# A change to a kernel

A Trainium2 kernel in raw Bass. Each change is traced through the code before it is run; then its result is given, and at the end why.

## The inputs

From the reference program:

~~~python
kernel_name = 'mk_gps_d1_gnn_r8_0c1124'
~~~

The reference program's inputs, by name, type and shape:

~~~text
x: float32 [2500, 512]
src: int32 [80000]
dst: int32 [80000]
L0_gnn_W_e: float32 [8, 512, 64]
L0_gnn_W_r: float32 [8, 512, 64]
L0_gnn_a: float32 [8, 320]
L0_mix_W_in: float32 [512, 512]
L0_mix_b_in: float32 [512]
L0_mix_Wq: float32 [64, 32]
L0_mix_Wk: float32 [64, 32]
L0_mix_Wv: float32 [64, 64]
L0_mix_W_out: float32 [512, 512]
L0_mix_b_out: float32 [512]
L0_ffn_gate_w: float32 [8, 512]
L0_ffn_w1: float32 [8, 256, 512]
L0_ffn_w2: float32 [8, 512, 256]
L0_ffn_w3: float32 [8, 256, 512]
L0_ffn_sw1: float32 [256, 512]
L0_ffn_sw2: float32 [512, 256]
~~~

## The kernel

This version passes the check below. Parts that the changes do not touch are left out, as marked.

~~~python
import concourse.bass as bass
from concourse import mybir
from contextlib import ExitStack
F32 = mybir.dt.float32
BF16 = mybir.dt.bfloat16
I32 = mybir.dt.int32
ALU = mybir.AluOpType
ACT = mybir.ActivationFunctionType
AX = mybir.AxisListType
N, E, F, HEADS, D = 2500, 80000, 512, 8, 64
SLICE, EXPERTS, INNER = 32, 8, 256
P = 128
L = 125
NB = N // L
KF = F // P
GROUP = 2
GE = GROUP * P
CHUNKS = P // HEADS
STRIP = P // KF
MAX_GROUPS = (E + NB * (GE - 1)) // GE
PIECE_GROUPS = -(-MAX_GROUPS // CHUNKS)
GROUPS = PIECE_GROUPS * CHUNKS
ST = GROUPS * GROUP
EP = ST * P
PIECE = EP // CHUNKS
PT = PIECE // P
ROW_BITS = P.bit_length() - 1
ROW_SETS = -(-E // (P * P))
SORT_BITS = ROW_BITS * 2 + (ROW_SETS - 1).bit_length()
LANE_AFTER = [m % 2 for m in range(SORT_BITS - ROW_BITS)]
EDGE_COLS = E // P
V_SETS = 3
V_ROWS = GROUPS // V_SETS
# ... lines 34 to 40 stand in the diff
PARTS = 3
PART_LOADS = 4
EW = F + HEADS
BIG = 1e38
SMALLEST = 1e-15
def linker(eng, sem, base=0):
    count = [0]
    def link(ins):
        count[0] += 1
        ins.then_inc(sem, 1)
        eng.wait_ge(sem, base + count[0])
    link.count = count
# ... lines 53 to 55 left out
        self.reg, self.scale, self.offset = reg, scale, offset
# ... lines 57 to 65 left out
def DS(start, size):
    return bass.ds(start.value() if isinstance(start, Count) else start, size)
def at_least(eng, sem, value):
    if isinstance(value, Count):
        eng.wait_ge(sem, value.value())
    elif not isinstance(value, int) or value > 0:
        eng.wait_ge(sem, value)
def in_turns(eng, turns, steps, bufs):
    last = max(behind for behind, _ in steps)
    assert last <= bufs
    for n in range(2 * bufs):
        for behind, step in steps:
            if n >= behind:
                step(n - behind, (n - behind) % bufs, (n - behind) // bufs)
    with eng.Fori(2, turns) as t:
        for q in range(bufs):
            for behind, step in steps:
                step(Count(t, bufs, q - behind), (q - behind) % bufs, Count(t, 1, (q - behind) // bufs))
    for n in range(turns * bufs, turns * bufs + last):
        for behind, step in steps:
            if n - behind < turns * bufs:
                step(n - behind, (n - behind) % bufs, (n - behind) // bufs)
# ... lines 88 to 91 left out
        "ident": sb("ident", [P, P], F32), "identb": sb("ident_bf", [P, P], BF16),
# ... lines 93 to 96 left out
def clear_semaphores(nc, sems):
    with nc.Block() as block:
        @block.gpsimd
        def _(pool):
# ... lines 101 to 107 stand in the diff
            return ctx.enter_context(nc.sbuf_tensor(name, shape, dt))
        def ps(name, shape):
            return ctx.enter_context(nc.psum_tensor(name, shape, F32))
        sems = []
        def sem(name):
            sems.append(ctx.enter_context(nc.semaphore(name)))
            return sems[-1]
        taken = [0]
        def of_space(size, dt=F32):
            taken[0] += size
            part = space[:, taken[0] - size:taken[0]]
# ... lines 119 to 124 left out
        WIDE = ROW_SETS * P
# ... lines 126 to 134 left out
        merged_i = early[0:V_ROWS, 0:V_SETS * GE].bitcast(I32).rearrange("p (c x) -> p c x", c=V_SETS)
        key_i, source_i = (early[:, V_SETS * GE + h * ST:V_SETS * GE + (h + 1) * ST].bitcast(I32) for h in range(2))
        source = early[:, V_SETS * GE + 2 * ST:V_SETS * GE + 3 * ST]
        ids_begin = V_SETS * GE + 3 * ST
        local_b = early[0:V_ROWS, ids_begin:ids_begin + V_SETS * GE // 2].bitcast(BF16).rearrange("p (c x) -> p c x", c=V_SETS)
        row_of = of_space(ST).rearrange("p (v j) -> p v j", j=GROUP)
        row_parts = [of_space(PARTS * EW // 2)[0:L, :].bitcast(BF16).rearrange("p (s c) -> p s c", s=PARTS) for h in range(2)]
        late = sb("sort_rows", [P, KF * F])
# ... lines 143 to 149 stand in the diff
        qt_all, kt_all = sb("qt_all", [P, 2, N]), sb("kt_all", [P, 2, N])
        flat_q, flat_k = (one[:, :, :].rearrange("p g n -> p (g n)") for one in (qt_all, kt_all))
        w_in_t = flat_q[:, 0:KF * F].rearrange("p (c f) -> p c f", c=KF)
        w_in = flat_k[:, 0:KF * F].rearrange("p (k f) -> p k f", k=KF)
        product = [one[:, KF * F:2 * KF * F].rearrange("p (k h d) -> p k h d", k=KF, h=HEADS) for one in (flat_q, flat_k)]
# ... lines 155 to 184 left out
        ends = sb("list_ends", [1, 2], I32)
# ... lines 186 to 188 left out
        iotas_ready, consts_ready, ends_set, edges_in, zeroed = (sem(n) for n in ("iotas_ready", "consts_ready", "ends_set", "edges_in", "zeroed"))
        w_in_in, mix_in, w_r_in, w_e_in, a_in, w_out_in = (sem(n) for n in ("w_in_in", "mix_in", "w_r_in", "w_e_in", "a_in", "w_out_in"))
        X_PARTS = 4
# ... lines 192 to 197 left out
        pick_set, keys_picked, map_done, merged_out = (sem(n) for n in ("pick_set", "keys_picked", "map_done", "merged_out"))
# ... lines 199 to 208 left out
        block = block_ctx.enter_context(nc.Block())
# ... lines 210 to 220 left out
        def _(sp):
            sp.dma_start(src_i, a["src"].rearrange("(p t) -> p t", t=EDGE_COLS)).then_inc(edges_in, 16)
            sp.dma_start(dst_i, a["dst"].rearrange("(p t) -> p t", t=EDGE_COLS)).then_inc(edges_in, 16)
            x_rows = a["x"].rearrange("(t p) f -> p t f", p=L)
            for i in range(X_PARTS):
# ... lines 226 to 233 stand in the diff
                sp.wait_ge(u_set, t + 1)
                sp.dma_start(tab_v[cols(t), :], row_v[t % 2][0:L, :]).then_inc(rows_out[t % 2], 16)
# ... lines 236 to 242 stand in the diff
                sp.wait_ge(rows_out[h], 48 * (NB // 2))
            sp.wait_ge(qk_done, NB)
            sp.wait_ge(merged_out, 64)
            per = NB // PART_LOADS
            for i in range(PART_LOADS):
                sp.dma_start(parts[:, i * per:(i + 1) * per, :, :].rearrange("p b s c -> p b (s c)"),
                             tab_parts[i * per * L:(i + 1) * per * L, :].rearrange("(b p) c -> p b c", p=L)).then_inc(parts_in, 16)
            sp.wait_ge(parts_in, 16 * PART_LOADS)
        @block.gpsimd
        def _(pool):
            g_ = nc.gpsimd
            g_.memset(wqk2[:, :], 0.0)
            g_.memset(wv2[:, :], 0.0).then_inc(zeroed, 1)
            g_.iota(row[:, :], pattern=[[1, P]], base=0, channel_multiplier=0, allow_small_or_imprecise_dtypes=True).then_inc(iotas_ready, 1)
            g_.iota(col[:, :], pattern=[[1, 1]], base=0, channel_multiplier=1, allow_small_or_imprecise_dtypes=True).then_inc(iotas_ready, 1)
            g_.memset(ones[:, :], 1.0).then_inc(consts_ready, 1)
            g_.memset(eps[:, :], 1e-5)
            g_.iota(parity_i[:, :], pattern=[[1, 1]], base=0, channel_multiplier=1).then_inc(iotas_ready, 1)
            g_.iota(row_iota[:, :], pattern=[[P, ROW_SETS]], base=0, channel_multiplier=1, allow_small_or_imprecise_dtypes=True).then_inc(iotas_ready, 1)
            g_.iota(v_iota[:, :], pattern=[[V_ROWS, V_SETS]], base=0, channel_multiplier=1, allow_small_or_imprecise_dtypes=True).then_inc(iotas_ready, 1)
# ... lines 263 to 269 stand in the diff
            g_.tensor_scalar(half_prd, a_row[:, :, 4, :], 0.5, None, ALU.mult).then_inc(square_link, 1)
            pool.wait_ge(fold_kept, 2)
            pool.wait_ge(w_e_in, 16 * KF)
            g_.tensor_tensor(product[0], w_e, a_part(0), ALU.mult).then_inc(product_set, 1)
            g_.tensor_tensor(product[1], w_e, a_part(1), ALU.mult).then_inc(product_set, 1)
            pool.wait_ge(w_r_in, 16 * KF)
            pool.wait_ge(term_set, 1)
            g_.tensor_tensor(product[0], w_r, a_part(2), ALU.mult).then_inc(product_set, 1)
# ... lines 278 to 280 left out
            def square(t):
# ... lines 282 to 285 left out
                g_.tensor_tensor(in_place_order(squares[0:L, t % 2, :]), h_r, h_r, ALU.mult).then_inc(square_link, 1)
                pool.wait_ge(square_link, t + 2)
                flat = squares[0:L, t % 2, :].rearrange("p (h d) -> p h d", h=HEADS)
                g_.tensor_tensor(flat, flat, half_prd[0:L, :, :], ALU.mult).then_inc(squares_set, 1)
            def subtract(t, part):
                if part == 0:
# ... lines 292 to 294 left out
                    g_.tensor_tensor(rest[0:L, t % 2, :], row_v[t % 2][0:L, 0:F], row_parts[t % 2][:, 0, 0:F], ALU.subtract).then_inc(rest1_set, 1)
                else:
                    pool.wait_ge(part1_set, t + 1)
                    g_.tensor_tensor(rest[0:L, t % 2, :], rest[0:L, t % 2, :], row_parts[t % 2][:, 1, 0:F], ALU.subtract).then_inc(rest2_set, 1)
# ... lines 299 to 305 left out
        def _(dve):
# ... lines 307 to 314 left out
            rows = [late[:, h * WIDE:(h + 1) * WIDE] for h in range(2)]
# ... lines 316 to 724 left out
        def _(act):
# ... lines 726 to 752 left out
            def reverse_rows(m):
                sets, at = sets_of(m), m % 2 * ROW_BITS % 2
# ... lines 755 to 757 left out
            def keep_mirror(m):
# ... lines 759 to 763 left out
                else:
                    half = sets_of(m) * P // 2
# ... lines 766 to 782 left out
            def part(t, n):
# ... lines 784 to 796 left out
            for t in range(NB):
# ... lines 798 to 822 left out
                sc.copy(row_s[t % 2][:, :], ps_sq[0:L, 0:2 * HEADS]).then_inc(s_kept, 1)
# ... lines 824 to 838 left out
            size = N // X_PARTS
# ... lines 840 to 843 left out
            for t in range(NB):
# ... lines 845 to 849 left out
                sc.copy(k_rows[t % 2][:, :], (ps_xt, ps_qk)[t % 2][0:L, 0:2 * P]).then_inc(k_kept, 1)
            for g in range(2):
                act.wait_ge(kxn_turned, g + 1)
                sc.copy(kxn_t[:, g, :, :].rearrange("p k n -> p (k n)"), ps_plain[:, g * F:(g + 1) * F]).then_inc(kxn_kept, 1)
            act.wait_ge(kvw_done, 1)
            act.wait_ge(rows_out[0], 48 * (NB // 2))
            act.wait_ge(rows_out[1], 48 * (NB // 2))
            sc.copy(kvw[:, 0, :], ps_hr[:, :])
# ... lines 858 to 867 stand in the diff
    with ExitStack() as ctx:
        def sb(name, shape, dt=F32):
            return ctx.enter_context(nc.sbuf_tensor(name, shape, dt))
        def ps(name, shape, dt=F32):
            return ctx.enter_context(nc.psum_tensor(name, shape, dt))
        def sem(name):
            return ctx.enter_context(nc.semaphore(name))
        def sbs(name, shape, dt=F32):
# ... lines 876 to 884 stand in the diff
        head_i, head_f = sb("head_i", [P, 1], I32), sb("head_f", [P, 1])
        head_sum, head_weight = sb("head_sum", [P, STRIP]), sb("head_weight", [P, KF, STRIP])
# ... lines 887 to 893 stand in the diff
        differed = sem("differed")
        score_kept, score_free = sem("score_kept"), sem("score_free")
        gathered = [sem(f"gathered{h}") for h in range(RING)]
        score_out = [sem(f"score_out{h}") for h in range(BUFS)]
        vectors_in, iota_set, vectors_set, link_s = sem("vectors_in"), sem("head_iota_set"), sem("vectors_set"), sem("score_link")
        block = ctx.enter_context(nc.Block())
        @block.sync
        def _(sp):
            for tile, part in ((a_abs, 3), (prd, 4)):
                for h in range(HEADS):
                    sp.dma_start(tile[h * R:(h + 1) * R, :], a["L0_gnn_a"][h, part * D:(part + 1) * D].rearrange("(c r) -> r c", r=R),
# ... lines 905 to 914 stand in the diff
                    sp.wait_ge(score_kept, t * BUFS + (h + 1))
                    for c in range(KF):
                        sp.dma_start(scores[c * HEADS:(c + 1) * HEADS, DS((BUFS * t + h) * GE, GE)],
                                     score[h][c * STRIP:c * STRIP + HEADS, :]).then_inc(score_out[h], 16)
                for h in range(BUFS):
                    sp.wait_ge(score_out[h], t * (16 * KF) + 16 * KF)
                    sp.sem_inc(score_free, 1)
        @block.gpsimd
        def _(pool):
            nc.gpsimd.iota(head_i[:, :], pattern=[[1, 1]], base=0, channel_multiplier=1).then_inc(iota_set, 1)
# ... lines 925 to 931 stand in the diff
                                                 bass.IndirectOffsetOnAxis(ap=edge["dst"][:, tile:tile + 1], axis=0)).then_inc(gathered[q], 16)
        @block.vector
        def _(dve):
# ... lines 935 to 945 left out
            link(v.scalar_tensor_tensor(prd[:, :], tiny[:, :], SMALLEST, prd[:, :], ALU.mult, ALU.add))
            link(v.reciprocal(corner[:, :], prd[:, :]))
            link(v.scalar_tensor_tensor(corner[:, :], corner[:, :], 2.0, a_abs[:, :], ALU.mult, ALU.mult))
# ... lines 949 to 961 stand in the diff
                at_least(dve, expanded, n * GROUP + (j + 1))
                v.tensor_tensor(w[q % RING][:, j, :].rearrange("p (a b) -> p a b", a=2), rows[q % RING][:, j, :].rearrange("p (a b) -> p a b", a=2),
                                ps_u[j][:, :, 0:HALF], ALU.subtract).then_inc(differed, 1)
            def differ_first(n, q, turn):
                differ(n, q, turn, 0)
# ... lines 967 to 979 stand in the diff
            pe.wait_ge(parts_in, 16 * PART_LOADS)
            block_of = {}
            def expand(n, q, j, b):
                at_least(pe, located, n + 1)
                at_least(pe, differed, n * GROUP + j - 1)
# ... lines 985 to 991 stand in the diff
                expand(n, q, 0, block_of[q])
            def expand_second(n, q, turn):
                expand(n, q, 1, block_of[q])
            def transpose(n, q, turn):
                at_least(pe, differed, n * GROUP + GROUP)
                at_least(pe, abs_set, n)
                for c in range(KF):
                    for j in range(GROUP):
# ... lines 1000 to 1044 stand in the diff
        carries, carry_p = sb("carries", [HEADS, CHUNKS, 2]), sb("carry_p", [P, 2])
        BATCH = 4
        batches = [(i, min(BATCH, PT - i)) for i in range(0, PT, BATCH)]
        STRETCH = 4 * BATCH
# ... lines 1049 to 1054 stand in the diff
        turned, kept = [sem(f"weights_turned{h}") for h in range(2)], [sem(f"weights_kept{h}") for h in range(2)]
        block = ctx.enter_context(nc.Block())
        @block.sync
        def _(sp):
            for k, part in enumerate(score_parts):
                sp.dma_start(part, scores[k * HEADS:(k + 1) * HEADS, :].rearrange("h (c x) -> (h c) x", c=CHUNKS)).then_inc(scores_in[k], 16)
            sp.wait_ge(ends_set, 1)
            sp.dma_start(carry[0:P, :], ends[:, :]).then_inc(ends_out, 16)
            sp.wait_ge(ends_out, 16)
            sp.dma_start(pieces[:, :, :], carry[0:P, :].rearrange("(h c) k -> h c k", c=CHUNKS)).then_inc(pieces_in, 16)
            sp.wait_ge(carries_set, 1)
# ... lines 1066 to 1110 stand in the diff
                act.wait_ge(shifted, n + 1)
                nc.scalar.activation(alpha[:, begin:end], alpha[:, begin:end], ACT.Exp).then_inc(exped, 1)
                for b, (i, size) in enumerate(batches):
                    if begin <= i * P < end:
                        act.wait_ge(turned[b % 2], b // 2 + 1)
                        for x in range(size):
                            ins = nc.scalar.copy(weights[:, :, i + x, :], ps_t[b % 2][:, x, :].rearrange("p (h c) -> p c h", h=HEADS))
# ... lines 1118 to 1123 stand in the diff
                    pe.wait_ge(kept[b % 2], b // 2)
                for x in range(size):
                    ins = nc.tensor.transpose(ps_t[b % 2][:, x, :], alpha[:, (i + x) * P:(i + x + 1) * P], const["ident"][:, :])
                ins.then_inc(turned[b % 2], 1)
def gather_messages(nc, const, edge, group_block, weights, tab_e, sums, denominators):
    row = const["row"]
    BUFS, RING, TURN = 3, 6, 12
    TURNS = GROUPS // TURN
    assert TURNS * TURN == GROUPS and TURN == 2 * RING
    with ExitStack() as ctx:
        def sb(name, shape, dt=F32):
            return ctx.enter_context(nc.sbuf_tensor(name, shape, dt))
        def sem(name):
            return ctx.enter_context(nc.semaphore(name))
        rows = [sb(f"rows_e{q}", [P, GROUP, F]) for q in range(RING)]
# ... lines 1139 to 1142 left out
        PAIR = GROUP * HEADS
# ... lines 1144 to 1147 left out
        messages_set, summed, added = (sem(n) for n in ("messages_set", "e_summed", "e_added"))
        gathered = [sem(f"e_gathered{q}") for q in range(RING)]
        link_s = sem("gather_link")
        tile_weights = weights.rearrange("p c i h -> p (c i) h")
        block = ctx.enter_context(nc.Block())
        @block.gpsimd
        def _(pool):
            for n in range(GROUPS):
                q = n % RING
                if n >= RING:
                    pool.wait_ge(messages_set, n - RING + 1)
                for j in range(GROUP):
                    tile = n * GROUP + j
                    nc.gpsimd.indirect_dma_start(rows[q][:, j, :], None, tab_e,
                                                 bass.IndirectOffsetOnAxis(ap=edge["dst"][:, tile:tile + 1], axis=0)).then_inc(gathered[q], 16)
        @block.vector
        def _(dve):
# ... lines 1165 to 1191 left out
        def _(pe):
            def add_edges(n, q, turn):
                h = q % BUFS
                at_least(pe, messages_set, n + 1)
                at_least(pe, added, n - BUFS + 1)
                for j in range(GROUP):
                    nc.tensor.matmul(ps_sum[h][:, :], onehot[h][:, j, :], messages[h][:, j, :], start=j == 0, stop=j == GROUP - 1)
                    ins = nc.tensor.matmul(ps_den[h][:, 0:HEADS], onehot[h][:, j, :],
                                           tile_weights[:, DS(n * GROUP + j, 1), :].rearrange("p o h -> p (o h)"),
                                           start=j == 0, stop=j == GROUP - 1)
                ins.then_inc(summed, 1)
            in_turns(nc.tensor, TURNS, ((0, add_edges),), TURN)
        @block.scalar
        def _(act):
            act.wait_ge(rows_laid, 1)
            def lay_weights(n, q, turn):
                if q % RING == 0:
                    at_least(act, messages_set, n - RING)
                    nc.scalar.copy(laid[q // RING], tile_weights[:, DS(n * GROUP, RING * GROUP), :].rearrange("p j h -> p (j h)")).then_inc(weights_laid, 1)
            in_turns(nc.scalar, TURNS, ((0, lay_weights),), TURN)
def route_and_share(nc, a, const, ffn, x_sb, sums, denominators, spare, raw_space, idle, tokens, tab_x, tab_r, residual_out):
    ident, tri, ones, row, eps = (const[k] for k in ("ident", "tri", "ones", "row", "eps"))
    IH = INNER // P
    CHUNK = 4
    NC = NB // CHUNK
    STAGED, RAWS = 4, 3
    HG = EXPERTS + INNER
# ... lines 1219 to 1227 left out
    with ExitStack() as ctx:
        def sb(name, shape, dt=F32):
            return ctx.enter_context(nc.sbuf_tensor(name, shape, dt))
        def ps(name, shape):
            return ctx.enter_context(nc.psum_tensor(name, shape, F32))
        def sem(name):
            return ctx.enter_context(nc.semaphore(name))
# ... lines 1235 to 1262 left out
        ids = sb("token_ids", [L, NB], I32)
# ... lines 1264 to 1275 left out
        block = ctx.enter_context(nc.Block())
# ... lines 1277 to 1284 left out
        def _(sp):
            sp.dma_start(gate_rows, a["L0_ffn_gate_w"]).then_inc(s["gate_in"], 16)
            def load(m):
                name, e = MATRICES[m]
                if m >= RAWS:
                    sp.wait_ge(weights_turned, m - RAWS + 1)
                whole = a[name][e, :, :] if name in ("L0_ffn_w1", "L0_ffn_w2", "L0_ffn_w3") else a[name]
                rows = raw[m % RAWS].rearrange("p (k i) -> p k i", k=KF) if wide(m) else raw[m % RAWS].rearrange("p (i f) -> p i f", f=F)
                sp.dma_start(rows, whole.rearrange("(k p) f -> p k f", p=P)).then_inc(loaded[m % RAWS], 16)
            for m in range(RAWS):
                load(m)
            for m in range(RAWS, len(MATRICES)):
                load(m)
        @block.gpsimd
        def _(pool):
            nc.gpsimd.iota(ids[:, :], pattern=[[L, NB]], base=1, channel_multiplier=1)
            nc.gpsimd.iota(tile_iota[:, :], pattern=[[1, TOKEN_TILES]], base=0, channel_multiplier=0, allow_small_or_imprecise_dtypes=True).then_inc(s["iotas"], 1)
            pool.wait_ge(s["iotas"], 1)
            for n in range(NB):
                pool.wait_ge(s["staged_set"], n + 1)
                nc.gpsimd.dma_start(tab_x[n * L:(n + 1) * L, :], staged[n % STAGED]).then_inc(xn2_out[n % STAGED], 16)
            for t in range(NB):
                pool.wait_ge(s["y_added"], t + 1)
                nc.gpsimd.dma_start(tab_r[t * L:(t + 1) * L, :], x_sb[:, t, :]).then_inc(residual_out, 16)
            for q in range(STAGED):
                pool.wait_ge(xn2_out[q], 16 * (NB // STAGED))
# ... lines 1311 to 1562 left out
def run_experts(nc, const, ffn, tokens, tab_x, tab_r, residual_out, out):
    ident = const["ident"]
    LAST = TOKEN_TILES - 1
    with ExitStack() as ctx:
        def sb(name, shape, dt=F32):
            return ctx.enter_context(nc.sbuf_tensor(name, shape, dt))
        def ps(name):
            return ctx.enter_context(nc.psum_tensor(name, [P, F], F32))
        def sem(name):
            return ctx.enter_context(nc.semaphore(name))
        rows, residual = sb("token_rows", [P, F]), sb("residual", [P, F])
# ... lines 1574 to 1578 left out
        block = ctx.enter_context(nc.Block())
        @block.gpsimd
        def _(pool):
# ... lines 1582 to 1596 left out
        def _(dve):
# ... lines 1598 to 1620 left out
        def _(pe):
# ... lines 1622 to 1624 left out
            def turn(t):
# ... lines 1626 to 1664 left out
        def _(act):
# ... lines 1666 to 1668 left out
            def keep_x(t):
                act.wait_ge(s["turned"], t + 2)
                act.wait_ge(s["up_done"], t + 1)
                sc.copy(x_t[:, :, :].rearrange("p k n -> p (k n)"), ps_t[:, :]).then_inc(s["kept"], 1)
            def tanh(t):
                act.wait_ge(s["up_done"], t + 2)
                act.wait_ge(s["hidden_set"], t + 1)
                sc.activation(gate[:, :], ps_up[:, 0:INNER], ACT.Tanh, scale=0.5).then_inc(s["tanh_set"], 1)
            def keep_hidden(t):
                act.wait_ge(s["h_turned"], t + 2)
                act.wait_ge(s["y_done"], t + 1)
                sc.copy(hidden_t[:, :, :].rearrange("p k n -> p (k n)"), ps_h[:, 0:INNER]).then_inc(s["h_kept"], 1)
# ... lines 1681 to 1687 left out
                keep_hidden(t)
            tanh(LAST)
            keep_hidden(LAST)
# ... lines 1691 to 1697 stand in the diff
    tab_x, tab_r = dram("token_rows_in", [N, F]), dram("residual_rows", [N, F])
    scores, carry = dram("scores", [KF * HEADS, EP]), dram("carry", [2 * P, 4])
    with ExitStack() as ctx:
        def sb(name, shape, dt=F32):
            return ctx.enter_context(nc.sbuf_tensor(name, shape, dt))
        def sem(name):
            return ctx.enter_context(nc.semaphore(name))
        const = make_constants(nc, sb)
        edge = {"dst": sb("edge_dst", [P, ST], I32), "local": sb("edge_local", [P, ST])}
        group_block = sb("group_block", [1, GROUPS], I32)
        x_sb = sb("x_sb", [L, NB, F])
        assert NB * PARTS * EW <= 2 * (NB * F + CHUNKS * PT * HEADS)
# ... lines 1710 to 1724 stand in the diff
        idle = [edge["local"][:, :], edge["dst"][:, :].bitcast(F32)]
        tokens = {"expert": sb("token_expert", [1, TOKEN_TILES], I32), "id": sb("token_id", [P, TOKEN_TILES], I32),
                  "place": sb("token_place", [P, TOKEN_TILES], I32)}
        residual_out = sem("residual_out")
        route_and_share(nc, a, const, ffn, x_sb, sums, denominators, sums_space[:, EXPERTS * INNER // P * F:NB * F], weights_space, idle, tokens, tab_x, tab_r, residual_out)
# ... lines 1730 to 1748 left out
~~~

## The check

Each version is built for the chip and then run in the instruction-level simulator with its race detector on. The run must end, and the outputs must be finite and agree with the reference within bounds. A version can fail by a data race, a semaphore race, a deadlock, NaN or inf, wrong values, a read of memory that it has not written, or a refusal by the build. The simulator fills memory that was never written with NaN and refuses most reads of bytes that still belong to an earlier tile. The race detector takes semaphore waits and drains, with what follows from them, as order. Queue order serves between TensorE's matmuls and transposes, except in the row-tile case below; on another engine it does not order a compute instruction's write after an earlier compute instruction's read, whatever the distance. It also counts as data races, when nothing orders them, two engines on one PSUM bank and 32-partition quadrant, reads included; two matmuls from different row tiles of one tiling mode into one bank and quadrant; and two Pool instructions in which different Q7 cores both read or both write the same 16 partitions, the cores being counted from each operand's start partition. A wait on an engine's compute instruction covers its earlier compute instructions. Most reads of SBUF or PSUM bytes last written under another tensor's name are refused, padding included.

## Change 1, to the kernel above

~~~diff
--- before.py
+++ after.py
@@ -34,7 +34,8 @@
 assert EDGE_COLS * P == E and V_ROWS * V_SETS == GROUPS and ROW_SETS == 5
 assert ROW_SETS * P * P >= E + GE
 KEY = 4096
-PAD_RECORD = (KEY - 1) * KEY
+PAD_SOURCE = KEY - 1
+PAD_RECORD = PAD_SOURCE * KEY
 ROUND = 12582912.0
 TOKEN_TILES = (N + EXPERTS * (P - 1)) // P
 R = D // KF
@@ -101,7 +102,7 @@
             first, last = sems[0].num, sems[-1].num
             assert [one.num for one in sems] == list(range(first, last + 1))
             pool.sem_clear(range(first, last + 1))
-def sort_and_project(nc, a, const, edge, group_block, merged, x_sb, space, tab_v, tab_e, tab_parts, parts, parts_in, local_ids):
+def sort_and_project(nc, a, const, edge, group_block, sources, x_sb, space, tab_v, tab_e, tab_parts, parts, parts_in, local_ids):
     ident, ones, eps, row, rowb, identb, tri, col = (const[k] for k in ("ident", "ones", "eps", "row", "rowb", "identb", "tri", "col"))
     with ExitStack() as ctx:
         def sb(name, shape, dt=F32):
@@ -143,7 +144,7 @@
         by_row = [late[:, h * WIDE:(h + 1) * WIDE].rearrange("p (a x) -> p a x", x=P) for h in range(2)]
         upper = late[:, 2 * WIDE:2 * WIDE + WIDE // 2].rearrange("p (a x) -> p a x", x=P // 2)
         block_row = late[:, 5 * WIDE // 2:5 * WIDE // 2 + GROUPS]
-        source_of = late[0:V_ROWS, 0:V_SETS * GE].bitcast(I32).rearrange("p (c x) -> p c x", c=V_SETS)
+        source_of = merged_i
         w_out = late[:, :].rearrange("p (k f) -> p k f", k=KF)
         final = by_row[0]
         w_v = sb("w_v", [P, KF, F])
@@ -226,8 +227,8 @@
                 at = slice(i * TILES_A_PART, (i + 1) * TILES_A_PART)
                 sp.dma_start(x_sb[:, at, :], x_rows[:, at, :]).then_inc(x_in[i], 16)
             sp.wait_ge(ends_set, 1)
-            sp.dma_start(merged[0:1, :], ends[:, 0:1]).then_inc(merged_out, 16)
-            sp.dma_start(merged[EP + 1:EP + 2, :], ends[:, 1:2]).then_inc(merged_out, 16)
+            sp.dma_start(sources[0:1, :], ends[:, 0:1]).then_inc(merged_out, 16)
+            sp.dma_start(sources[EP + 1:EP + 2, :], ends[:, 1:2]).then_inc(merged_out, 16)
             for t in range(NB):
                 sp.wait_ge(he_kept, t + 1)
                 sp.dma_start(tab_e[cols(t), :], row_e[0:L, t % 2, :]).then_inc(rows_out[t % 2], 16)
@@ -236,7 +237,7 @@
                 sp.wait_ge(part2_set, t + 1)
                 sp.dma_start(tab_parts[cols(t), :], row_parts[t % 2].rearrange("p s c -> p (s c)")).then_inc(rows_out[t % 2], 16)
             sp.wait_ge(map_done, 1)
-            sp.dma_start(merged[1:1 + EP, :].rearrange("(c v x) o -> v c (x o)", c=V_SETS, v=V_ROWS), merged_i[:, :, :]).then_inc(merged_out, 16)
+            sp.dma_start(sources[1:1 + EP, :].rearrange("(c v x) o -> v c (x o)", c=V_SETS, v=V_ROWS), source_of[:, :, :]).then_inc(merged_out, 16)
             sp.dma_start(local_ids.rearrange("(c v) x -> v c x", c=V_SETS), local_b[:, :, :]).then_inc(merged_out, 16)
             sp.dma_start(w_out, a["L0_mix_W_out"].rearrange("(k p) f -> p k f", p=P)).then_inc(w_out_in, 16)
             for h in range(2):
@@ -263,7 +264,7 @@
             g_.iota(head_row_i[:, :], pattern=[[1, 1]], base=0, channel_multiplier=1).then_inc(iotas_ready, 1)
             g_.iota(head_col[:, :, :], pattern=[[-2, 2], [1, P // SLICE], [0, SLICE]], base=0, channel_multiplier=0,
                     allow_small_or_imprecise_dtypes=True).then_inc(iotas_ready, 1)
-            g_.memset(ends[:, :], PAD_RECORD).then_inc(ends_set, 1)
+            g_.memset(ends[:, :], PAD_SOURCE).then_inc(ends_set, 1)
             def a_part(i):
                 return a_row[:, :, i, :].unsqueeze(1).broadcast_to([P, KF, HEADS, D])
             pool.wait_ge(a_in, 16)
@@ -858,10 +859,10 @@
             sc.copy(kvw[:, 1, :], ps_he[:, :]).then_inc(kvw_kept, 1)
         block_ctx.close()
         clear_semaphores(nc, sems)
-def score_edges(nc, a, const, edge, group_block, tab_v, parts, parts_in, scores, merged, keys, keys_in, local_ids):
+def score_edges(nc, a, const, edge, group_block, tab_v, parts, parts_in, scores, sources, keys, keys_in, local_ids, node_terms):
     ident, row, col = const["ident"], const["row"], const["col"]
     BUFS, RING, TURN = 3, 6, 12
-    ID_GROUPS, ID_SETS = 3, 4
+    ID_GROUPS, ID_SETS, HOTS, PAIR = 3, 4, 4, 2
     TURNS = GROUPS // TURN
     assert TURNS * TURN == GROUPS and GROUP == 2 and ID_GROUPS * ID_SETS == TURN
     HALF = EW // 2
@@ -876,9 +877,11 @@
             return [sb(f"{name}{h}", shape, dt) for h in range(BUFS)]
         rows = [sb(f"rows_v{q}", [P, GROUP, EW]) for q in range(RING)]
         ids = [sb(f"edge_ids{s}", [L, ID_GROUPS * GE], BF16) for s in range(ID_SETS)]
-        onehot_t = sbs("source_onehot_t", [L, GROUP, P], BF16)
-        w, w_abs = rows, sbs("w_abs", [P, KF, GE])
-        z = sbs("z", [P, KF, GE])
+        distance = [sb(f"id_distance{h}", [L, GE], BF16) for h in range(2)]
+        onehot_t = [sb(f"source_onehot_t{h}", [L, GROUP, P], BF16) for h in range(HOTS)]
+        minus_col, one = sb("minus_col", [P, 1]), sb("one", [P, 1])
+        w, w_abs = rows, [sb(f"w_abs{h}", [P, KF, GE]) for h in range(PAIR)]
+        z = [sb(f"z{h}", [P, KF, GE]) for h in range(PAIR)]
         score = sbs("score", [P, GE])
         a_abs, prd, minus_prd = sb("a_abs", [P, KF]), sb("prd", [P, KF]), sb("minus_prd", [P, KF])
         tiny, corner = sb("tiny", [P, KF]), sb("corner", [P, KF])
@@ -887,7 +890,7 @@
         ps_w = ps("ps_w", [P, KF, GE])
         ps_u = [ps(f"ps_u{j}", [P, 2, 512]) for j in range(GROUP)]
         ps_heads = [ps(f"ps_heads{h}", [P, 512]) for h in range(2)]
-        located = sem("located")
+        distant, located, collected = sem("distant"), sem("located"), sem("collected")
         ids_in = [sem(f"ids_in{s}") for s in range(ID_SETS)]
         expanded, turned, abs_set = sem("expanded"), sem("w_turned"), sem("abs_set")
         z_set, summed = sem("z_set"), sem("summed")
@@ -905,10 +908,10 @@
                                  allow_slow_non_contiguous=True).then_inc(vectors_in, 16)
             for h in range(HEADS):
                 rows_of_head = slice(h * CHUNKS, (h + 1) * CHUNKS)
-                sp.dma_start(keys[rows_of_head, 1:PIECE + 1], merged[1:1 + EP, :].rearrange("(c x) o -> c (x o)", c=CHUNKS)).then_inc(keys_in, 16)
-                sp.dma_start(keys[rows_of_head, 0:1], merged[0:EP, :].rearrange("(c x) o -> c (x o)", c=CHUNKS)[:, 0:1],
+                sp.dma_start(keys[rows_of_head, 1:PIECE + 1], sources[1:1 + EP, :].rearrange("(c x) o -> c (x o)", c=CHUNKS)).then_inc(keys_in, 16)
+                sp.dma_start(keys[rows_of_head, 0:1], sources[0:EP, :].rearrange("(c x) o -> c (x o)", c=CHUNKS)[:, 0:1],
                              allow_slow_non_contiguous=True).then_inc(keys_in, 16)
-                sp.dma_start(keys[rows_of_head, PIECE + 1:PIECE + 2], merged[2:2 + EP, :].rearrange("(c x) o -> c (x o)", c=CHUNKS)[:, PIECE - 1:PIECE],
+                sp.dma_start(keys[rows_of_head, PIECE + 1:PIECE + 2], sources[2:2 + EP, :].rearrange("(c x) o -> c (x o)", c=CHUNKS)[:, PIECE - 1:PIECE],
                              allow_slow_non_contiguous=True).then_inc(keys_in, 16)
             with nc.sync.Fori(0, GROUPS // BUFS) as t:
                 for h in range(BUFS):
@@ -925,7 +928,7 @@
             for n in range(GROUPS):
                 q = n % RING
                 if n >= RING:
-                    pool.wait_ge(summed, n - RING + 1)
+                    pool.wait_ge(collected, n - RING + 1)
                 for j in range(GROUP):
                     tile = n * GROUP + j
                     nc.gpsimd.indirect_dma_start(rows[q][:, j, :], None, tab_v,
@@ -949,13 +952,9 @@
             link(v.tensor_scalar(minus_prd[:, :], prd[:, :], -0.5, None, ALU.mult))
             for c in range(KF):
                 ins = v.tensor_scalar(head_weight[:, c, :], head_sum[:, :], minus_prd[:, c:c + 1], None, ALU.mult)
-            link(ins)
+            v.memset(one[:, :], 1.0)
+            link(v.tensor_scalar(minus_col[:, :], col[:, :], -1.0, None, ALU.mult))
             dve.sem_inc(vectors_set, 1)
-            def locate(n, q, turn):
-                at_least(dve, ids_in[q // ID_GROUPS], turn * 16 + 16)
-                at_least(dve, expanded, (n - BUFS + 1) * GROUP)
-                x = q % ID_GROUPS * GE
-                v.tensor_scalar(onehot_t[q % BUFS][:, :, :].rearrange("p j e -> p (j e)"), ids[q // ID_GROUPS][:, x:x + GE], col[0:L, 0:1], None, ALU.is_equal).then_inc(located, 1)
             def differ(n, q, turn, j):
                 if j == 0:
                     at_least(dve, gathered[q % RING], turn * (32 * GROUP) + 16 * GROUP * (q // RING + 1))
@@ -967,13 +966,13 @@
             def differ_second(n, q, turn):
                 differ(n, q, turn, 1)
             def multiply(n, q, turn):
-                h = q % BUFS
+                h = q % PAIR
                 at_least(dve, abs_set, n + 1)
-                at_least(dve, summed, n - BUFS + 1)
+                at_least(dve, summed, n - PAIR + 1)
                 for c in range(KF):
                     ins = v.scalar_tensor_tensor(z[h][:, c, :], w_abs[h][:, c, :], corner[:, c:c + 1], w_abs[h][:, c, :], ALU.subtract, ALU.mult)
                 ins.then_inc(z_set, 1)
-            in_turns(v, TURNS, ((2, differ_first), (2, differ_second), (4, multiply), (0, locate)), TURN)
+            in_turns(v, TURNS, ((2, differ_first), (2, differ_second), (4, multiply)), TURN)
         @block.tensor
         def _(pe):
             pe.wait_ge(vectors_set, 1)
@@ -985,7 +984,7 @@
                 for half in range(2):
                     for part in range(PARTS):
                         rows_of_part = parts[:, DS(b, 1), part, half * HALF:(half + 1) * HALF].rearrange("p o c -> p (o c)")
-                        ins = nc.tensor.matmul(ps_u[j][:, half, 0:HALF], onehot_t[q % BUFS][:, j, :], rows_of_part, start=part == 0, stop=part == PARTS - 1)
+                        ins = nc.tensor.matmul(ps_u[j][:, half, 0:HALF], onehot_t[q % HOTS][:, j, :], rows_of_part, start=part == 0, stop=part == PARTS - 1)
                 ins.then_inc(expanded, 1)
             def expand_first(n, q, turn):
                 block_of[q] = pe.value_load(group_block[0:1, DS(n, 1)], min_val=0, max_val=NB - 1)
@@ -1000,45 +999,54 @@
                         ins = nc.tensor.transpose(ps_w[:, c, j * P:(j + 1) * P], w[q % RING][:, j, c * P:(c + 1) * P], ident[:, :])
                 ins.then_inc(turned, 1)
             def add_heads(n, q, turn):
-                h = q % BUFS
+                h = q % PAIR
                 at_least(pe, z_set, n + 1)
                 at_least(pe, score_kept, n - 1)
                 for c in range(KF):
                     strip = ps_heads[q % 2][c * STRIP:(c + 1) * STRIP, 0:GE]
                     ins = nc.tensor.matmul(strip, head_weight[:, c, :], z[h][:, c, :], start=True, stop=True)
-                for j in range(GROUP):
-                    strip = ps_heads[q % 2][j * STRIP:j * STRIP + HEADS, j * P:(j + 1) * P]
-                    ins = nc.tensor.matmul(strip, w[q % RING][:, j, F:EW], ident[:, :], start=False, stop=True, skip_group_check=True)
                 ins.then_inc(summed, 1)
             in_turns(nc.tensor, TURNS, ((2, expand_first), (2, expand_second), (5, add_heads), (3, transpose)), TURN)
         @block.scalar
         def _(act):
             sc = nc.scalar
+            act.wait_ge(vectors_set, 1)
             def fetch_ids(n, q, turn):
                 if q % ID_GROUPS == 0:
-                    at_least(act, located, n - TURN + ID_GROUPS)
+                    at_least(act, distant, n - TURN + ID_GROUPS)
                     act.dma_start(ids[q // ID_GROUPS][:, :], local_ids[DS(n, ID_GROUPS), :].rearrange("g x -> (g x)").partition_broadcast(L)).then_inc(ids_in[q // ID_GROUPS], 16)
+            def measure(n, q, turn):
+                at_least(act, ids_in[q // ID_GROUPS], turn * 16 + 16)
+                x = q % ID_GROUPS * GE
+                sc.activation(distance[q % 2][:, :], ids[q // ID_GROUPS][:, x:x + GE], ACT.Abs, bias=minus_col[0:L, 0:1]).then_inc(distant, 1)
+            def locate(n, q, turn):
+                at_least(act, distant, n + 1)
+                at_least(act, expanded, (n - HOTS + 1) * GROUP)
+                sc.activation(onehot_t[q % HOTS][:, :, :].rearrange("p j e -> p (j e)"), distance[q % 2][:, :], ACT.Relu, bias=one[0:L, 0:1], scale=-1.0).then_inc(located, 1)
+            def collect(n, q, turn):
+                sc.copy(node_terms[:, DS(n * GROUP, GROUP), :], w[q % RING][:, :, F:EW]).then_inc(collected, 1)
             def magnitudes(n, q, turn):
-                h = q % BUFS
+                h = q % PAIR
                 at_least(act, turned, n + 1)
-                at_least(act, z_set, n - BUFS + 1)
+                at_least(act, z_set, n - PAIR + 1)
                 sc.activation(w_abs[h][:, :, :], ps_w[:, :, :], ACT.Abs).then_inc(abs_set, 1)
             def keep_scores(n, q, turn):
                 at_least(act, summed, n + 1)
                 at_least(act, score_free, n - BUFS + 1)
                 sc.copy(score[q % BUFS][:, :], ps_heads[q % 2][:, 0:GE]).then_inc(score_kept, 1)
-            in_turns(sc, TURNS, ((9, magnitudes), (0, fetch_ids), (11, keep_scores)), TURN)
-def softmax_weights(nc, const, scores, keys, keys_in, carry, weights, from_left, sums, denominators):
+            in_turns(sc, TURNS, ((9, magnitudes), (0, fetch_ids), (5, measure), (6, locate), (9, collect), (11, keep_scores)), TURN)
+def softmax_weights(nc, const, scores, keys, keys_in, carry, weights, node_terms, sums_space, denominators):
     with ExitStack() as ctx:
         def sb(name, shape, dt=F32):
             return ctx.enter_context(nc.sbuf_tensor(name, shape, dt))
         def sem(name):
             return ctx.enter_context(nc.semaphore(name))
-        reset = sb("reset", [P, PIECE + 1])
-        alpha, from_right, in_last = sb("alpha", [P, PIECE]), sb("from_right", [P, PIECE]), sb("in_last", [P, PIECE], BF16)
-        in_first = keys[:, 0:PIECE].bitcast(F32)
+        reset = keys[:, 0:PIECE + 1].bitcast(F32)
+        alpha, highest, in_first = sb("alpha", [P, PIECE]), sb("highest", [P, PIECE]), sb("in_first", [P, PIECE], BF16)
+        in_last = sums_space[:, PIECE:PIECE + PIECE // 2].bitcast(BF16)
+        from_left = sums_space[:, 0:PIECE]
         lowest = sb("lowest", [P, 1])
-        score_parts = (alpha[:, :], from_right[:, :], from_left, weights.rearrange("p c i h -> p (c i h)"))
+        score_parts = (alpha[:, :], highest[:, :], from_left, weights.rearrange("p c i h -> p (c i h)"))
         ends = sb("ends", [P, 4])
         pieces = sb("pieces", [HEADS, CHUNKS, 4])
         state = sb("state", [HEADS, CHUNKS, 2])
@@ -1049,6 +1057,10 @@
         stretches = [(i * P, min(i + STRETCH, PT) * P) for i in range(0, PT, STRETCH)]
         ps_t = [ctx.enter_context(nc.psum_tensor(f"ps_weight_t{h}", [P, BATCH, P], F32)) for h in range(2)]
         scores_in = [sem(f"scores_in{k}") for k in range(KF)]
+        BANKS = 6
+        ps_terms = [ctx.enter_context(nc.psum_tensor(f"ps_terms{h}", [P, BATCH, P], F32)) for h in range(BANKS)]
+        by_piece = node_terms[:, :, :].rearrange("p (c i) h -> p i h c", c=CHUNKS)
+        terms_turned, terms_added = sem("terms_turned"), sem("terms_added")
         link_s, ends_set, ends_out, pieces_in = sem("softmax_link"), sem("ends_set"), sem("ends_out"), sem("pieces_in")
         carries_set, carries_out, carry_in = sem("carries_set"), sem("carries_out"), sem("carry_in")
         shifted, exped = sem("shifted"), sem("exped")
@@ -1066,45 +1078,55 @@
             sp.dma_start(carry[P:2 * P, 0:2].rearrange("(h c) k -> h c k", c=CHUNKS), carries[:, :, :]).then_inc(carries_out, 16)
             sp.wait_ge(carries_out, 16)
             sp.dma_start(carry_p[:, :], carry[P:2 * P, 0:2]).then_inc(carry_in, 16)
+        @block.gpsimd
+        def _(pool):
+            nc.gpsimd.memset(denominators[:, :, :], 0.0)
+            nc.gpsimd.memset(sums_space[:, PIECE + PIECE // 2:NB * F], 0.0)
+            pool.wait_ge(ends_set, 1)
+            nc.gpsimd.memset(sums_space[:, 0:PIECE], 0.0)
+            pool.wait_ge(shifted, len(stretches))
+            nc.gpsimd.memset(sums_space[:, PIECE:PIECE + PIECE // 2], 0.0)
         @block.vector
         def _(dve):
             v = nc.vector
             link = linker(dve, link_s)
             dve.wait_ge(keys_in, 16 * 3 * HEADS)
             v.memset(lowest[:, :], -BIG)
-            link(v.tensor_scalar(keys[:, :], keys[:, :], KEY.bit_length() - 1, None, ALU.logical_shift_right))
             link(v.tensor_tensor(reset[:, :], keys[:, 1:PIECE + 2], keys[:, 0:PIECE + 1], ALU.not_equal))
             link(v.tensor_scalar(reset[:, :], reset[:, :], -BIG, None, ALU.mult))
             floor = lowest[:, 0:1].broadcast_to([P, PIECE])
-            v.tensor_tensor_scan(in_first, reset[:, 0:PIECE], floor, 0.0, ALU.add, ALU.max)
+            v.tensor_tensor_scan(in_first[:, :], reset[:, 0:PIECE], floor, 0.0, ALU.add, ALU.max)
             link(v.tensor_tensor_scan(in_last[:, ::-1], reset[:, 1:PIECE + 1][:, ::-1], floor, 0.0, ALU.add, ALU.max))
             v.tensor_copy(ends[:, 2:3], in_first[:, PIECE - 1:PIECE])
             v.tensor_copy(ends[:, 3:4], in_last[:, 0:1])
+            dve.wait_ge(scores_in[0], 16)
+            for b, (i, size) in enumerate(batches):
+                at = slice(i * P, (i + size) * P)
+                dve.wait_ge(terms_turned, b + 1)
+                ins = v.tensor_tensor(alpha[:, at], ps_terms[b % BANKS][:, 0:size, :].rearrange("p x e -> p (x e)"), alpha[:, at], ALU.add)
+                ins.then_inc(terms_added, 1)
+            dve.wait_ge(terms_added, len(batches))
             for k in range(1, KF):
-                dve.wait_ge(scores_in[0], 16)
                 dve.wait_ge(scores_in[k], 16)
                 link(v.tensor_tensor(score_parts[0], score_parts[0], score_parts[k], ALU.add))
             link(v.scalar_tensor_tensor(alpha[:, :], alpha[:, :], 0.2, alpha[:, :], ALU.mult, ALU.max))
-            v.tensor_tensor_scan(from_left[:, :], reset[:, 0:PIECE], alpha[:, :], -BIG, ALU.add, ALU.max)
-            link(v.tensor_tensor_scan(from_right[:, ::-1], reset[:, 1:PIECE + 1][:, ::-1], alpha[:, ::-1], -BIG, ALU.add, ALU.max))
+            link(v.tensor_tensor_scan(from_left[:, :], reset[:, 0:PIECE], alpha[:, :], -BIG, ALU.add, ALU.max))
+            link(v.tensor_tensor_scan(highest[:, ::-1], reset[:, 1:PIECE + 1][:, ::-1], from_left[:, ::-1], -BIG, ALU.add, ALU.max))
             v.tensor_copy(ends[:, 0:1], from_left[:, PIECE - 1:PIECE])
-            link(v.tensor_copy(ends[:, 1:2], from_right[:, 0:1]))
+            link(v.tensor_copy(ends[:, 1:2], highest[:, 0:1]))
             dve.sem_inc(ends_set, 1)
-            link(v.tensor_tensor(from_right[:, :], from_left[:, :], from_right[:, :], ALU.max))
             dve.wait_ge(pieces_in, 16)
             v.tensor_tensor_scan(state[:, :, 0], pieces[:, :, 2], pieces[:, :, 0], -BIG, ALU.add, ALU.max)
             v.tensor_tensor_scan(state[:, ::-1, 1], pieces[:, ::-1, 3], pieces[:, ::-1, 1], -BIG, ALU.add, ALU.max)
             link(v.memset(carries[:, :, :], -BIG))
             v.tensor_copy(carries[:, 1:CHUNKS, 0], state[:, 0:CHUNKS - 1, 0])
             v.tensor_copy(carries[:, 0:CHUNKS - 1, 1], state[:, 1:CHUNKS, 1]).then_inc(carries_set, 1)
-            v.memset(denominators[:, :, :], 0.0)
             dve.wait_ge(carry_in, 16)
             for begin, end in stretches:
                 at = slice(begin, end)
-                link(v.scalar_tensor_tensor(from_right[:, at], in_first[:, at], carry_p[:, 0:1], from_right[:, at], ALU.add, ALU.max))
-                link(v.scalar_tensor_tensor(from_right[:, at], in_last[:, at], carry_p[:, 1:2], from_right[:, at], ALU.add, ALU.max))
-                v.tensor_tensor(alpha[:, at], alpha[:, at], from_right[:, at], ALU.subtract).then_inc(shifted, 1)
-            v.memset(sums[:, :, :], 0.0)
+                link(v.scalar_tensor_tensor(highest[:, at], in_first[:, at], carry_p[:, 0:1], highest[:, at], ALU.add, ALU.max))
+                link(v.scalar_tensor_tensor(highest[:, at], in_last[:, at], carry_p[:, 1:2], highest[:, at], ALU.add, ALU.max))
+                v.tensor_tensor(alpha[:, at], alpha[:, at], highest[:, at], ALU.subtract).then_inc(shifted, 1)
         @block.scalar
         def _(act):
             for n, (begin, end) in enumerate(stretches):
@@ -1118,6 +1140,12 @@
                         ins.then_inc(kept[b % 2], 1)
         @block.tensor
         def _(pe):
+            for b, (i, size) in enumerate(batches):
+                if b >= BANKS:
+                    pe.wait_ge(terms_added, b - BANKS + 1)
+                for x in range(size):
+                    ins = nc.tensor.transpose(ps_terms[b % BANKS][:, x, :], by_piece[:, i + x, :, :], const["ident"][:, :])
+                ins.then_inc(terms_turned, 1)
             for b, (i, size) in enumerate(batches):
                 pe.wait_ge(exped, i // STRETCH + 1)
                 if b >= 2:
@@ -1691,7 +1719,7 @@
 def program(nc, a, out):
     def dram(name, shape, dt=F32):
         return nc.dram_tensor(name, shape, dt, kind="Internal").ap()
-    merged = dram("sorted_records", [EP + 2, 1], I32)
+    sources = dram("sorted_sources", [EP + 2, 1], I32)
     local_ids = dram("local_ids", [GROUPS, GE], BF16)
     tab_v, tab_e = dram("target_rows", [N, EW]), dram("message_rows", [N, F])
     tab_parts = dram("source_parts", [N, PARTS * EW], BF16)
@@ -1710,15 +1738,15 @@
         edge_space, denominators = sb("edge_space", [P, NB * F + CHUNKS * PT * HEADS]), sb("denominators", [L, NB, HEADS])
         parts = edge_space[0:L, 0:NB * PARTS * EW // 2].bitcast(BF16).rearrange("p (b s c) -> p b s c", b=NB, s=PARTS)
         parts_in = sem("parts_in")
-        sort_and_project(nc, a, const, edge, group_block, merged, x_sb, edge_space[:, :], tab_v, tab_e, tab_parts, parts, parts_in, local_ids)
+        sort_and_project(nc, a, const, edge, group_block, sources, x_sb, edge_space[:, :], tab_v, tab_e, tab_parts, parts, parts_in, local_ids)
         sums_space = edge_space[:, 0:NB * F]
         weights_space = edge_space[:, NB * F:NB * F + CHUNKS * PT * HEADS]
         weights = weights_space.rearrange("p (c i h) -> p c i h", c=CHUNKS, h=HEADS)
         sums = sums_space[0:L, :].rearrange("p (b f) -> p b f", b=NB)
         keys_in = sem("keys_in")
-        with nc.sbuf_tensor("keys", [P, PIECE + 2], I32) as keys:
-            score_edges(nc, a, const, edge, group_block, tab_v, parts, parts_in, scores, merged, keys, keys_in, local_ids)
-            softmax_weights(nc, const, scores, keys, keys_in, carry, weights, sums_space[:, 0:PIECE], sums, denominators)
+        with nc.sbuf_tensor("keys", [P, PIECE + 2], I32) as keys, nc.sbuf_tensor("node_terms", [P, ST, HEADS], F32) as node_terms:
+            score_edges(nc, a, const, edge, group_block, tab_v, parts, parts_in, scores, sources, keys, keys_in, local_ids, node_terms)
+            softmax_weights(nc, const, scores, keys, keys_in, carry, weights, node_terms, sums_space, denominators)
         gather_messages(nc, const, edge, group_block, weights, tab_e, sums, denominators)
         ffn = {"up": sb("up_t", [P, KF, EXPERTS, 2 * INNER]), "down": sums_space[:, 0:EXPERTS * INNER // P * F].rearrange("p (e i f) -> p e i f", e=EXPERTS, f=F),
                "gate_up": sb("gate_up_t", [P, KF, EXPERTS + INNER]), "shared_down": sb("shared_down_t", [P, INNER // P, F])}
~~~

### Trace

1. Hunks in order.
 - PAD_SOURCE = 4095 is named; PAD_RECORD is the same number.
 - `source_of = merged_i` moves source_of from `late` onto `early`.
 - DRAM `sources` replaces `merged`; `ends` is filled with PAD_SOURCE.
 - score_edges: HOTS = 4 onehot buffers, two `distance` buffers, PAIR = 2 for w_abs and z, new `minus_col` and `one`, new semaphores distant and collected.
 - Pool waits collected instead of summed.
 - DVE loses locate; ACT gains measure, locate, collect.
 - add_heads loses the start=False matmuls.
 - softmax: reset lies over keys, in_last and from_left lie in sums_space, six ps_terms banks are added, Pool does the memsets.
 - `node_terms` [P, ST, 8] is allocated beside keys.

2. Sizes. MAX_GROUPS = (80000+20*255)//256 = 332, PIECE_GROUPS = 21, GROUPS = 336, ST = 672, EP = 86016, PIECE = 5376, PT = 42, NB = 20, TURNS = 28.

3. Does the source table hold the right thing? PAD_RECORD >> 12 = 4095, so the two end values match shifted pads, and softmax drops its shift. The line that computes source_of is left out, as are the readers of merged_i around it; the in-place use cannot be judged. The printed DMA waits `map_done` and reads source_of from `early`, while the w_out load targets `late`, a different tensor.

4. SBUF in score_edges, bytes per partition: edge_space 62464, edge 5376, x_sb 40960, keys 21512, node_terms 21504, rows 24960, ids 6144, w_abs 8192, z 8192, score 3072, onehot 2048, distance 1024, denominators 640, group_block 1344: 207432, plus about 740 of small tiles. The softmax block holds 153800 of shared tiles plus 21504+21504+10752 = 207560, plus about 550. Before the change softmax had reset (21508) where node_terms (21504) now stands, so it was about as large. The constants (about 2.5 KB seen) leave the total near 210.8 KB against about 212,800. The constants are partly left out, but the growth over the passing peak is only some tens of bytes.

5. PSUM. score_edges: ps_w 2 banks, ps_u 4, ps_heads 2, which is 8 as before. softmax: ps_t 2 plus ps_terms 6, each [4,128] fp32 = 2 KiB, which is 8. Both fit.

6. ACT operands. measure computes Abs(id - col), with fp32 bias minus_col[0:L]; locate computes Relu(1 - distance): 1 on equality, 0 otherwise. Ids below 125 and their differences are exact in bf16. DVE writes minus_col and one before `dve.sem_inc(vectors_set, 1)`; the link on the minus_col instruction covers the memset before it. ACT starts with `act.wait_ge(vectors_set, 1)`. Those reads are ordered.

7. ids reuse. fetch_ids(n) at q%3 == 0 waits distant >= n-9, meaning measure(0..n-10) is done; the slot's last reader is measure(n-12+2) = measure(n-10). Covered exactly.

8. distance reuse, the new two-deep ring on ACT. The writer is `sc.activation(distance[q % 2][:, :], ...).then_inc(distant, 1)`, whose only wait is `at_least(act, ids_in[q // ID_GROUPS], turn * 16 + 16)`. The reader is locate, which waits distant >= n+1: the write-to-read direction is ordered. Does anything order measure(n) after the read by locate(n-2)?
 With steps (5, measure), (6, locate), in the prologue:
 - i=5: measure(0) writes distance[0].
 - i=6: measure(1) writes distance[1]; locate(0) waits distant >= 1 and reads distance[0].
 - i=7: magnitudes, collect and keep_scores do not run yet; fetch_ids(7) does nothing since 7%3 = 1; measure(2) waits ids_in[0] >= 16, already met for measure(0), then writes distance[0].
 Between locate(0) and measure(2) on ACT there is no wait on located or on anything following it. ids_in[0] comes from a DMA issued at i=0, before locate(0).

9. Could a steady trip close it through another engine? At trip i, measure(i-5) overwrites what locate(i-7) reads, which was issued in trip i-1. The strongest wait in between is magnitudes(i-9): turned >= i-8. PE issues transpose(i-9) in its trip i-6, after expand(i-8), which waited located >= i-7, so locate(i-8) is complete, one short of locate(i-7). Its abs_set >= i-9 points at magnitudes(i-10), issued at the head of ACT trip i-1, before locate(i-7). keep_scores(i-12) waits summed >= i-11, older still; z_set >= i-10 is older too. Nothing covers the read in the middle trips, nor in the last ones (measure(335) against locate(333), same distances).

10. The check states that outside TensorE queue order does not order a write after an earlier read, whatever the distance. ACT is such an engine, so strict FIFO issue does not help. Step 8 is therefore a write-after-read race on distance[0], on every schedule.

11. Remaining places, briefly. onehot: locate(n) waits expanded >= 2(n-3), so expand(n-4) has read slot n%4; ordered. collect(n) reads w columns 512..519 just after magnitudes(n) waited turned n+1, which follows differed for both halves; Pool reuses the row slot after collected n-5, and collect follows the turned wait that covers the transposes. w_abs: magnitudes(n) waits z_set >= n-1, covering multiply(n-2). z: multiply waits summed >= n-1, covering add_heads(n-2). No cycle shows: each awaited step was issued in an earlier or the same trip.

12. Softmax. by_piece transposes [P, (h c)] into rows h*16+c, matching keys. ps_terms reuse waits terms_added >= b-5, covering b-6. Pool clears 0:5376 after ends_set, which follows the link covering from_left's last read; 5376:8064 is cleared after all `shifted`, whose last instruction follows the in_last read; 8064:10240 is touched by nobody else there. reset overlaps keys with out[i] written at the lower of the two inputs' columns, which an ascending pass gets right. None of this fails.

13. Weighing: the certain fault is the unordered reuse of `distance` on ACT, first met at measure(2) against locate(0). The in-place source_of rests on unseen lines and is only a possibility. The forecast is a data race report.

Verdict before the run: it fails with a data race (chance of passing: 8 in 100).

### Result

The version was refused by the build.

~~~text
AssertionError: matmul: the stationary operand (lhsT) lowers to [[5376, 128], [1, 8], [336, 16]], which must be a [K, M] pattern with exactly one free dimension (got 3 dims including the partition dim); slice or rearrange lhsT so its free dims merge (the compiler back end: "RHS AP can only have one free dimension")
  line 1774, in kernel: program(nc, args, out)
  line 1749, in program: softmax_weights(nc, const, scores, keys, keys_in, carry, weights, node_terms, sums_space, denominators)
  line 1141, in softmax_weights: @block.tensor
  line 1147, in _: ins = nc.tensor.transpose(ps_terms[b % BANKS][:, x, :], by_piece[:, i + x, :, :], const["ident"][:, :])
~~~

## Trying a fix

The message says that the stationary operand of the transpose has three dimensions: [5376, 128], [1, 8], [336, 16]. They come from change 1's `by_piece`. In `node_terms` [P, ST, HEADS] a head is 1 element apart and a piece is PT * HEADS = 42 * 8 = 336 apart, so h and c cannot merge into one step. A matmul takes one free dimension there. The repair must store the terms so that both share a step. With [P, HEADS, ST], heads are 672 = 16 * 42 apart and pieces 42 apart, hence 128 columns of step 42 in the order h * 16 + c. Only the write in `collect` must follow; a repacking copy would need more space. The build stopped before the race of steps 8 to 10 could show. `measure` therefore also needs a wait for `locate(n - 2)`, `located` at n - 1.

~~~diff
--- before.py
+++ after.py
@@ -1018,4 +1018,5 @@
             def measure(n, q, turn):
                 at_least(act, ids_in[q // ID_GROUPS], turn * 16 + 16)
+                at_least(act, located, n - 1)
                 x = q % ID_GROUPS * GE
                 sc.activation(distance[q % 2][:, :], ids[q // ID_GROUPS][:, x:x + GE], ACT.Abs, bias=minus_col[0:L, 0:1]).then_inc(distant, 1)
@@ -1025,5 +1026,5 @@
                 sc.activation(onehot_t[q % HOTS][:, :, :].rearrange("p j e -> p (j e)"), distance[q % 2][:, :], ACT.Relu, bias=one[0:L, 0:1], scale=-1.0).then_inc(located, 1)
             def collect(n, q, turn):
-                sc.copy(node_terms[:, DS(n * GROUP, GROUP), :], w[q % RING][:, :, F:EW]).then_inc(collected, 1)
+                sc.copy(node_terms[:, :, DS(n * GROUP, GROUP)], w[q % RING][:, :, F:EW].rearrange("p j h -> p h j")).then_inc(collected, 1)
             def magnitudes(n, q, turn):
                 h = q % PAIR
@@ -1060,5 +1061,5 @@
         BANKS = 6
         ps_terms = [ctx.enter_context(nc.psum_tensor(f"ps_terms{h}", [P, BATCH, P], F32)) for h in range(BANKS)]
-        by_piece = node_terms[:, :, :].rearrange("p (c i) h -> p i h c", c=CHUNKS)
+        by_piece = node_terms[:, :, :].rearrange("p h t -> p (h t)").rearrange("p (g i) -> p i g", i=PT)
         terms_turned, terms_added = sem("terms_turned"), sem("terms_added")
         link_s, ends_set, ends_out, pieces_in = sem("softmax_link"), sem("ends_set"), sem("ends_out"), sem("pieces_in")
@@ -1145,5 +1146,5 @@
                     pe.wait_ge(terms_added, b - BANKS + 1)
                 for x in range(size):
-                    ins = nc.tensor.transpose(ps_terms[b % BANKS][:, x, :], by_piece[:, i + x, :, :], const["ident"][:, :])
+                    ins = nc.tensor.transpose(ps_terms[b % BANKS][:, x, :], by_piece[:, i + x, :], const["ident"][:, :])
                 ins.then_inc(terms_turned, 1)
             for b, (i, size) in enumerate(batches):
@@ -1745,5 +1746,5 @@
         sums = sums_space[0:L, :].rearrange("p (b f) -> p b f", b=NB)
         keys_in = sem("keys_in")
-        with nc.sbuf_tensor("keys", [P, PIECE + 2], I32) as keys, nc.sbuf_tensor("node_terms", [P, ST, HEADS], F32) as node_terms:
+        with nc.sbuf_tensor("keys", [P, PIECE + 2], I32) as keys, nc.sbuf_tensor("node_terms", [P, HEADS, ST], F32) as node_terms:
             score_edges(nc, a, const, edge, group_block, tab_v, parts, parts_in, scores, sources, keys, keys_in, local_ids, node_terms)
             softmax_weights(nc, const, scores, keys, keys_in, carry, weights, node_terms, sums_space, denominators)
~~~

The stationary operand becomes one free dimension of 128 elements at step 42, and `node_terms` keeps its 21504 bytes per partition. Each `collect` writes eight heads by two tiles, in matching order on both sides. The wait on `located` names `locate(n - 2)`, issued one ACT trip earlier, so it adds no cycle. The remaining risks are the left-out lines around `source_of`, the scans over reused space, and a refusal of the split output slice. A pass is more likely than not. Chance of passing: 77 in 100.

The patched version passed the check.

The run confirms that the new layout builds and that the whole version passes, though it was not run on a chip. The patch cures the refusal by storing the same terms in mergeable order, and gives up no part of the change. The wait in `measure` covers exactly `locate(n - 2)`; no run tested it alone. "a repacking copy would need more space" is false: `sums_space[:, PIECE + PIECE // 2:NB * F]` holds 2176 spare columns until it must be zero, which is room to repack 17 transposes' inputs of 128 columns at a time.

## Why change 1 failed

The rule that decides the case is the build's, stated in its message: a stationary operand keeps exactly one free dimension. The Trainium skill's page "TensorE: Matmul & The Clock Gate" gives a transpose as a matmul with the data as one operand. Before the change the node terms were no stationary view of this kind: `add_heads` took `w[q % RING][:, j, F:EW]`, one dimension of 8 adjacent elements.

On a chip. The build refuses this version, so no program exists and nothing reaches a chip.

The trace in hindsight. Step 12 went wrong. It said "by_piece transposes [P, (h c)] into rows h*16+c, matching keys" and closed on the order of the rows, assuming that h and c form one dimension. Step 6 checked the operands of the new activations, but no step did so for the new transpose. Step 11 also gave a false reason against a cycle, that each awaited step was issued in an earlier or the same trip: `expand_first(n)` runs in PE's trip n + 2 and awaits `locate(n)`, issued in ACT's trip n + 6. With ACT's trips counted six lower, each awaited step is in an earlier trip, or in the same trip without closing a cycle, and the patched version met no deadlock.

The race of steps 8 to 10 holds by the stated rule, though no run reported it: the build stopped first, and the patched version already has the wait. Step 13 ranked that race first, but a build refusal comes before any race report.

To carry over. When a change feeds a transpose or matmul from a rearranged view, write out the step and count of every dimension left after indexing. Outside the DoubleRow modes, a stationary operand whose free dimensions do not merge into one is refused by the build.
